# A change to a kernel

A Trainium2 kernel in raw Bass. Each change is traced through the code before it is run; then its result is given, and at the end why.

## The kernel

This version passes the check below.

~~~python
from contextlib import ExitStack
import concourse.bass as bass
from concourse import mybir
F32 = mybir.dt.float32
BF16 = mybir.dt.bfloat16
FP16 = mybir.dt.float16
I32 = mybir.dt.int32
ALU = mybir.AluOpType
ACT = mybir.ActivationFunctionType
AX = mybir.AxisListType
P = 128
PARTS = 3
BANK = 512
CHUNK_E = 8
QUARTERS = 4
ROWS = 125
SELECTED = 14
AHEAD = 10
MADE_AHEAD = 2
HIGH_AT, LOW_AT = 1, 2
LAYER1_AT, LAYER2_AT, LAYER3_AT = 2, 4, 6
def field_order(vocab):
    by_size = sorted(range(len(vocab)), key=lambda f: (vocab[f], f))
    return by_size[:SELECTED] + sorted(by_size[SELECTED:])
def at_least(engine, sem, value):
    if not (isinstance(value, int) and value <= 0):
        engine.wait_ge(sem, value)
def dlrm_tower(nc, ids, ids_by_field, tables, w_inner, dense, w1z, w1d, b1, w2, b2, w3, out):
    B, F = ids.shape
    E = tables[0].shape[1]
    U = w_inner.shape[1]
    KD = dense.shape[0]
    H1 = w1z.shape[1]
    H2 = w2.shape[1]
    M1, M2 = H1 // P, H2 // P
    TILES = B // P
    PAIRS = TILES // 2
    PB = 2 * P
    K = PARTS * F
    CHUNKS = E // CHUNK_E
    CCOLS = CHUNK_E * P
    CQ = CHUNKS // QUARTERS
    EQ = E // QUARTERS
    NS = SELECTED
    NG = F - NS
    GROUPS = NS // 2
    blocks = [tables[j].shape[0] // ROWS for j in range(NS)]
    C = blocks[0]
    assert U == P and K <= P and B % PB == 0 and M1 * PB == 2 * BANK and M2 * PB == BANK
    assert all(tables[j].shape[0] % ROWS == 0 and tables[j].shape[0] <= 2048 for j in range(NS))
    assert all(c == C for c in blocks) and GROUPS == CHUNKS - 1
    with ExitStack() as ctx:
        def sb(name, shape, dt):
            return ctx.enter_context(nc.sbuf_tensor(name, shape, dt))
        def sem(name):
            return ctx.enter_context(nc.semaphore(name))
        def sems(name, n=2):
            return [sem(f"{name}{k}") for k in range(n)]
        scratch = nc.dram_tensor("ids_fp16", [TILES, NS, P], FP16, kind="Internal").ap()
        idx = sb("idx", [P, 2, F], I32)
        emb = sb("emb", [P, 2, NG, E], F32)
        split = sb("split", [P, 2, E, P], BF16)
        moved = sb("moved", [P, 2, E, P], BF16)
        squares = sb("squares", [U, 2, EQ + 1, P], F32)
        table_parts = sb("table_parts", [ROWS, NS, C, PARTS, E], BF16)
        ids_all = sb("ids_all", [P, 2, NS, P], FP16)
        row_int = sb("row_int", [ROWS, C], I32)
        row_of = sb("row_of", [ROWS, C, P], FP16)
        onehot = sb("onehot", [ROWS, 4, 2, C, P], BF16)
        z = sb("z", [U, PB], F32)
        w_rep = sb("w_rep", [K, U], F32)
        w_parts = sb("w_parts", [K, PARTS, U], BF16)
        w1z_sb = sb("w1z_sb", [U, H1], F32)
        w1d_sb = sb("w1d_sb", [KD, H1], F32)
        w2_sb = sb("w2_sb", [P, M1, H2], F32)
        w3_sb = sb("w3_sb", [P, M2], F32)
        b1_sb = sb("b1_sb", [P, M1], F32)
        b2_sb = sb("b2_sb", [P, M2], F32)
        dense_sb = sb("dense_sb", [KD, B], F32)
        h1 = sb("h1", [P, M1, PB], F32)
        h2 = sb("h2", [P, M2, PB], F32)
        y_sb = sb("y_sb", [1, B], F32)
        stage = moved[0:ROWS, :, :, :].rearrange("p k e b -> p (k e b)").bitcast(F32)[:, 0:NS * C * E].rearrange(
            "p (j c e) -> p j c e", j=NS, c=C)
        ids_int = split[0:NS, 0, :, :].rearrange("p e b -> p (e b)").bitcast(I32)[:, 0:B]
        ids_half = split[0:NS, 1, :, :].rearrange("p e b -> p (e b)").bitcast(FP16)[:, 0:B]
        delta = ctx.enter_context(nc.psum_tensor("delta", [P, 2, CCOLS], F32))
        chosen = ctx.enter_context(nc.psum_tensor("chosen", [P, 2, BANK], F32))
        hid = ctx.enter_context(nc.psum_tensor("hid", [P, 2 * BANK], F32))
        hid2 = hid[:, 0:BANK]
        yps = hid[:, BANK:2 * BANK]
        ids_ready = sems("ids_ready")
        ids_int_ready = sem("ids_int_ready")
        ids_half_ready = sem("ids_half_ready")
        ids_scratched = sem("ids_scratched")
        ids_all_ready = sems("ids_all_ready")
        gathered = sems("gathered")
        transposed = sems("transposed")
        rows_counted = sem("rows_counted")
        row_of_ready = sem("row_of_ready")
        table_loaded = sems("table_loaded", GROUPS)
        table_high = sem("table_high")
        table_rest = sem("table_rest")
        table_mid = sem("table_mid")
        table_low = sem("table_low")
        onehot_ready = sem("onehot_ready")
        chosen_ready = sem("chosen_ready")
        chosen_placed = sem("chosen_placed")
        pad_zero = sem("pad_zero")
        w_loaded = sem("w_loaded")
        mlp_loaded = sem("mlp_loaded")
        w_step = sem("w_step")
        high_ready = sem("high_ready")
        rest_ready = sem("rest_ready")
        mid_ready = sem("mid_ready")
        low_ready = sem("low_ready")
        delta_ready = sem("delta_ready")
        squared = sem("squared")
        reduced = sem("reduced")
        hid1_ready = sem("hid1_ready")
        h1_ready = sem("h1_ready")
        hid2_ready = sem("hid2_ready")
        h2_ready = sem("h2_ready")
        y_ready = sem("y_ready")
        y_free = sem("y_free")
        stored = sem("stored")
        gather_gate = sem("gather_gate")
        sync_gate = sem("sync_gate")
        MLP_LOADS = 7
        MAIN = ROWS - ROWS % 16
        block = ctx.enter_context(nc.Block())
        def tile_after(q, k, n):
            return q + (k + n) // 2, (k + n) % 2
        def turn_ahead(q, k, c, n, last):
            d, g = (c + n) // CHUNKS, (c + n) % CHUNKS
            if g == GROUPS or (last and k + d > 1):
                return None
            return (*tile_after(q, k, d), g)
        @block.sync
        def _(sp):
            def load_ids(q, k):
                sp.dma_start(idx[:, k, :], ids[bass.ds(q * PB + k * P, P), :]).then_inc(ids_ready[k], 16)
            def load_ids_all(q, k):
                src = scratch[bass.ds(q * 2 + k, 1), :, :].rearrange("t j b -> (t j b)")
                sp.dma_start(ids_all[:, k, :, :].rearrange("p j b -> p (j b)"),
                             src.partition_broadcast(P)).then_inc(ids_all_ready[k], 16)
            def transpose_tile(q, k):
                sp.wait_ge(low_ready, 2 * q + k + 1)
                sp.sem_inc(sync_gate, 1)
                sp.wait_ge(chosen_placed, (2 * q + k + 1) * GROUPS)
                sp.sem_inc(sync_gate, 1)
                at_least(sp, delta_ready, (2 * q + k - 1) * CHUNKS)
                sp.sem_inc(sync_gate, 1)
                sp.dma_start_transpose(moved[:, k, :, :], split[:, k, :, :].rearrange("b e r -> b (e r)")
                                       ).then_inc(transposed[k], 16)
            def refill(q, k):
                sp.wait_ge(gathered[k], (q + 1) * (16 * NG))
                sp.sem_inc(sync_gate, 1)
                sp.wait_ge(onehot_ready, (2 * q + k + 1) * GROUPS)
                sp.sem_inc(sync_gate, 1)
                load_ids(q + 1, k)
                load_ids_all(q + 1, k)
            def step(q):
                for k in range(2):
                    transpose_tile(q, k)
                    refill(q, k)
            load_ids(0, 0)
            sp.dma_start(ids_int, ids_by_field[0:NS, :]).then_inc(ids_int_ready, 16)
            sp.wait_ge(ids_half_ready, 1)
            sp.dma_start(scratch.rearrange("t j b -> j t b"), ids_half.rearrange("j (t b) -> j t b", b=P)
                         ).then_inc(ids_scratched, 16)
            sp.wait_ge(ids_scratched, 16)
            for k in range(2):
                load_ids_all(0, k)
            load_ids(0, 1)
            for n in range(PARTS):
                sp.dma_start(w_rep[n * F:(n + 1) * F, :], w_inner).then_inc(w_loaded, 16)
            for dst, src in ((w1z_sb[:], w1z), (w1d_sb[:], w1d), (w2_sb[:], w2.rearrange("(k p) n -> p k n", p=P)),
                             (w3_sb[:], w3), (b1_sb[:], b1), (b2_sb[:], b2), (dense_sb[:], dense)):
                sp.dma_start(dst, src).then_inc(mlp_loaded, 16)
            sp.wait_ge(pad_zero, 1)
            step(0)
            with sp.Fori(1, PAIRS - 1) as q:
                step(q)
            for k in range(2):
                transpose_tile(PAIRS - 1, k)
            sp.wait_ge(y_free, PAIRS + 1)
            sp.dma_start(out.rearrange("b n -> n b"), y_sb[:]).then_inc(stored, 16)
            sp.wait_ge(stored, 16)
        @block.gpsimd
        def _(pool):
            def gather_pair(q):
                for k in range(2):
                    pool.wait_ge(ids_ready[k], q * 16 + 16)
                    at_least(pool, low_ready, 2 * q + k - 1)
                    pool.sem_inc(gather_gate, 1)
                    for f in range(NG):
                        nc.gpsimd.indirect_dma_start(
                            emb[:, k, f, :], None, tables[NS + f][:],
                            bass.IndirectOffsetOnAxis(ap=idx[:, k, NS + f:NS + f + 1], axis=0)
                        ).then_inc(gathered[k], 16)
            nc.gpsimd.iota(row_int[:], [[1, C]], base=0, channel_multiplier=C).then_inc(rows_counted, 1)
            gather_pair(0)
            with pool.Fori(1, PAIRS) as q:
                gather_pair(q)
        def gathered_part(k, part):
            at = part * F + NS
            return split[:, k, :, at:at + NG].rearrange("b e f -> b f e")
        @block.scalar
        def _(act):
            def split_high(q, k):
                act.wait_ge(gathered[k], q * (16 * NG) + 16 * NG)
                at_least(act, transposed[k], q * 16)
                nc.scalar.copy(gathered_part(k, 0), emb[:, k, :, :]).then_inc(high_ready, 1)
            def split_mid(q, k):
                act.wait_ge(rest_ready, 2 * q + k + 1)
                nc.scalar.copy(gathered_part(k, 1), emb[:, k, :, :]).then_inc(mid_ready, 1)
            def place_chosen(q, k, g):
                act.wait_ge(chosen_ready, (2 * q + k) * GROUPS + g + 1)
                if g == 0:
                    at_least(act, transposed[k], q * 16)
                dst = split[:, k, :, 0:K].rearrange("b e (n f) -> b f n e", n=PARTS)
                nc.scalar.copy(dst[:, 2 * g:2 * g + 2, :, :],
                               chosen[:, (k + g) % 2, 0:2 * PARTS * E].rearrange("b (j n e) -> b j n e", j=2, n=PARTS)
                               ).then_inc(chosen_placed, 1)
            def square(q, k, c):
                n = (2 * q + k) * CHUNKS + c
                act.wait_ge(delta_ready, n + 1)
                slot = c // CQ % 2
                if c % CQ == 0:
                    at_least(act, reduced, (2 * q + k) * QUARTERS + c // CQ - 1)
                e0 = c % CQ * CHUNK_E
                nc.scalar.activation(squares[:, slot, e0:e0 + CHUNK_E, :].rearrange("u e b -> u (e b)"),
                                     delta[:, c % 2, :], ACT.Square).then_inc(squared, 1)
            def relu1(q):
                act.wait_ge(hid1_ready, q + 1)
                for m in range(M1):
                    nc.scalar.activation(h1[:, m, :], hid[:, m * PB:(m + 1) * PB], ACT.Relu,
                                         bias=b1_sb[:, m:m + 1]).then_inc(h1_ready, 1)
            def relu2(q):
                act.wait_ge(hid2_ready, q + 1)
                for m in range(M2):
                    nc.scalar.activation(h2[:, m, :], hid2[:, m * PB:(m + 1) * PB], ACT.Relu,
                                         bias=b2_sb[:, m:m + 1]).then_inc(h2_ready, 1)
            def copy_y(q):
                act.wait_ge(y_ready, q + 1)
                nc.scalar.copy(y_sb[:, bass.ds(q * PB, PB)], yps[0:1, 0:PB]).then_inc(y_free, 1)
            mlp = {LAYER1_AT: relu1, LAYER2_AT: relu2, LAYER3_AT: copy_y}
            def step(q, first=False, last=False):
                for k in range(2):
                    ahead = not (last and k == 1)
                    for c in range(CHUNKS):
                        if turn := turn_ahead(q, k, c, AHEAD, last):
                            place_chosen(*turn)
                        if not first and k == 0 and c in mlp:
                            mlp[c](q - 1)
                        square(q, k, c)
                        if ahead and c == HIGH_AT:
                            split_high(*tile_after(q, k, 1))
                        if ahead and c == LOW_AT:
                            split_mid(*tile_after(q, k, 1))
            for j in range(NS):
                for rows in (slice(0, MAIN), slice(MAIN, ROWS)):
                    act.dma_start(stage[rows, j, :, :], tables[j].rearrange("(p c) e -> p c e", p=ROWS)[rows, :, :]
                                  ).then_inc(table_loaded[j // 2], 16)
            for g in range(GROUPS + 2):
                if g < GROUPS:
                    act.wait_ge(table_loaded[g], 4 * 16)
                    for j in (2 * g, 2 * g + 1):
                        last = nc.scalar.copy(table_parts[:, j, :, 0, :], stage[:, j, :, :])
                    last.then_inc(table_high, 1)
                if 0 < g <= GROUPS:
                    act.wait_ge(table_rest, g)
                    for j in (2 * g - 2, 2 * g - 1):
                        last = nc.scalar.copy(table_parts[:, j, :, 1, :], stage[:, j, :, :])
                    last.then_inc(table_mid, 1)
                if g == 2:
                    act.wait_ge(pad_zero, 1)
                if g >= 2:
                    place_chosen(0, 0, g - 2)
            split_high(0, 0)
            split_mid(0, 0)
            for n in range(CHUNKS, AHEAD):
                place_chosen(0, 1, n - CHUNKS)
            act.wait_ge(mlp_loaded, 16 * MLP_LOADS)
            act.sem_inc(y_free, 1)
            step(0, first=True)
            with act.Fori(1, PAIRS - 1) as q:
                step(q)
            step(PAIRS - 1, last=True)
            relu1(PAIRS - 1)
            relu2(PAIRS - 1)
            copy_y(PAIRS - 1)
        @block.vector
        def _(dve):
            def split_rest(q, k):
                dve.wait_ge(high_ready, 2 * q + k + 1)
                nc.vector.tensor_tensor(emb[:, k, :, :], emb[:, k, :, :], gathered_part(k, 0),
                                        ALU.subtract).then_inc(rest_ready, 1)
            def split_low(q, k):
                dve.wait_ge(mid_ready, 2 * q + k + 1)
                nc.vector.tensor_tensor(gathered_part(k, 2), emb[:, k, :, :], gathered_part(k, 1),
                                        ALU.subtract).then_inc(low_ready, 1)
            def make_onehot(q, k, g):
                n = (2 * q + k) * GROUPS + g
                if g == 0:
                    dve.wait_ge(ids_all_ready[k], q * 16 + 16)
                at_least(dve, chosen_ready, n - 2)
                for j in (2 * g, 2 * g + 1):
                    last = nc.vector.tensor_tensor(
                        onehot[:, g % 4, j % 2, :, :],
                        ids_all[0:ROWS, k, j, :].unsqueeze(1).to_broadcast([ROWS, C, P]), row_of[:], ALU.is_equal)
                last.then_inc(onehot_ready, 1)
            def reduce_quarter(q, k, r, first=False):
                n = (2 * q + k) * QUARTERS + r
                dve.wait_ge(squared, (2 * q + k) * CHUNKS + (r + 1) * CQ)
                at_least(dve, reduced, n)
                if r == QUARTERS - 1:
                    if not first and k == 0:
                        dve.wait_ge(hid1_ready, q)
                    dst = z[:, k * P:(k + 1) * P]
                else:
                    dst = squares[:, (r + 1) % 2, EQ, :]
                nc.vector.tensor_reduce(dst, squares[:, r % 2, 0:EQ + (r > 0), :].rearrange("u e b -> u b e"),
                                        AX.X, ALU.add).then_inc(reduced, 1)
            def step(q, first=False, last=False):
                for k in range(2):
                    ahead = not (last and k == 1)
                    for c in range(CHUNKS):
                        if turn := turn_ahead(q, k, c, AHEAD + MADE_AHEAD, last):
                            make_onehot(*turn)
                        if ahead and c == HIGH_AT:
                            split_rest(*tile_after(q, k, 1))
                        if ahead and c == LOW_AT:
                            split_low(*tile_after(q, k, 1))
                        if c % CQ == CQ - 1:
                            reduce_quarter(q, k, c // CQ, first)
            dve.wait_ge(ids_int_ready, 16)
            nc.vector.tensor_copy(ids_half, ids_int).then_inc(ids_half_ready, 1)
            dve.wait_ge(rows_counted, 1)
            nc.vector.tensor_copy(row_of[:], row_int[:].unsqueeze(2).to_broadcast([ROWS, C, P])
                                  ).then_inc(row_of_ready, 1)
            dve.wait_ge(row_of_ready, 1)
            dve.wait_ge(ids_scratched, 16)
            nc.vector.memset(split[:, :, :, K:P], 0.0).then_inc(pad_zero, 1)
            for g in range(GROUPS + 1):
                if g < GROUPS:
                    dve.wait_ge(table_high, g + 1)
                    for j in (2 * g, 2 * g + 1):
                        last = nc.vector.tensor_tensor(stage[:, j, :, :], stage[:, j, :, :],
                                                       table_parts[:, j, :, 0, :], ALU.subtract)
                    last.then_inc(table_rest, 1)
                if g > 0:
                    dve.wait_ge(table_mid, g)
                    for j in (2 * g - 2, 2 * g - 1):
                        last = nc.vector.tensor_tensor(table_parts[:, j, :, 2, :], stage[:, j, :, :],
                                                       table_parts[:, j, :, 1, :], ALU.subtract)
                    last.then_inc(table_low, 1)
                    make_onehot(0, 0, g - 1)
            dve.wait_ge(w_loaded, 16 * PARTS)
            done = 0
            for n in range(PARTS):
                nc.vector.tensor_copy(w_parts[:, n, :], w_rep[:]).then_inc(w_step, 1)
                done += 1
                if n < PARTS - 1:
                    dve.wait_ge(w_step, done)
                    nc.vector.tensor_tensor(w_rep[:], w_rep[:], w_parts[:, n, :], ALU.subtract).then_inc(w_step, 1)
                    done += 1
                    dve.wait_ge(w_step, done)
            split_rest(0, 0)
            split_low(0, 0)
            for n in range(CHUNKS, AHEAD + MADE_AHEAD):
                make_onehot(0, 1, n - CHUNKS)
            step(0, first=True)
            with dve.Fori(1, PAIRS - 1) as q:
                step(q)
            step(PAIRS - 1, last=True)
        @block.tensor
        def _(pe):
            def choose(q, k, g):
                n = (2 * q + k) * GROUPS + g
                pe.wait_ge(onehot_ready, n + 1)
                at_least(pe, chosen_placed, n - 1)
                for j in (2 * g, 2 * g + 1):
                    at = j % 2 * PARTS * E
                    for c in range(C):
                        last = nc.tensor.matmul(chosen[:, (k + g) % 2, at:at + PARTS * E], onehot[:, g % 4, j % 2, c, :],
                                                table_parts[:, j, c, :, :].rearrange("p n e -> p (n e)"),
                                                start=(c == 0), stop=(c == C - 1))
                last.then_inc(chosen_ready, 1)
            def product(q, k, c):
                n = (2 * q + k) * CHUNKS + c
                at_least(pe, squared, n - 1)
                for part in range(PARTS):
                    for h in range(CCOLS // BANK):
                        e0 = c * CHUNK_E + h * (BANK // P)
                        last = nc.tensor.matmul(delta[:, c % 2, h * BANK:(h + 1) * BANK], w_parts[:, part, :],
                                                moved[0:K, k, e0:e0 + BANK // P, :].rearrange("r e b -> r (e b)"),
                                                start=(part == 0), stop=(part == PARTS - 1))
                last.then_inc(delta_ready, 1)
            def layer1(q):
                pe.wait_ge(reduced, (q + 1) * (2 * QUARTERS))
                pe.wait_ge(y_free, q + 1)
                for m in range(M1):
                    o = hid[:, m * PB:(m + 1) * PB]
                    nc.tensor.matmul(o, w1z_sb[:, m * P:(m + 1) * P], z[:], start=True, stop=False)
                    last = nc.tensor.matmul(o, w1d_sb[:, m * P:(m + 1) * P], dense_sb[:, bass.ds(q * PB, PB)],
                                            start=False, stop=True)
                last.then_inc(hid1_ready, 1)
            def layer2(q):
                pe.wait_ge(h1_ready, q * M1 + M1)
                for m in range(M2):
                    for j in range(M1):
                        last = nc.tensor.matmul(hid2[:, m * PB:(m + 1) * PB], w2_sb[:, j, m * P:(m + 1) * P],
                                                h1[:, j, :], start=(j == 0), stop=(j == M1 - 1))
                last.then_inc(hid2_ready, 1)
            def layer3(q):
                pe.wait_ge(h2_ready, q * M2 + M2)
                for j in range(M2):
                    last = nc.tensor.matmul(yps[0:1, 0:PB], w3_sb[:, j:j + 1], h2[:, j, :],
                                            start=(j == 0), stop=(j == M2 - 1))
                last.then_inc(y_ready, 1)
            mlp = {LAYER1_AT: layer1, LAYER2_AT: layer2, LAYER3_AT: layer3}
            def step(q, first=False, last=False):
                for k in range(2):
                    for c in range(CHUNKS):
                        if turn := turn_ahead(q, k, c, AHEAD, last):
                            choose(*turn)
                        if not first and k == 0 and c in mlp:
                            mlp[c](q - 1)
                        if c == 0:
                            pe.wait_ge(transposed[k], q * 16 + 16)
                        product(q, k, c)
            for g in range(GROUPS):
                pe.wait_ge(table_low, g + 1)
                choose(0, 0, g)
            for n in range(CHUNKS, AHEAD):
                choose(0, 1, n - CHUNKS)
            pe.wait_ge(w_step, 2 * PARTS - 1)
            pe.wait_ge(mlp_loaded, 16 * MLP_LOADS)
            step(0, first=True)
            with pe.Fori(1, PAIRS - 1) as q:
                step(q)
            step(PAIRS - 1, last=True)
            layer1(PAIRS - 1)
            layer2(PAIRS - 1)
            layer3(PAIRS - 1)
def kernel(**inputs):
    import numpy as np
    import concourse.bacc as bacc
    from concourse.bass_utils import run_bass_kernel_spmd
    nc = bacc.Bacc("TRN2", target_bir_lowering=False, num_devices=1)
    arrays = {}
    def dram(name, a):
        arrays[name] = np.ascontiguousarray(a)
        return nc.dram_tensor(name, a.shape, mybir.dt.from_np(a.dtype), kind="ExternalInput").ap()
    fields = inputs["ids"].shape[1]
    order = field_order([inputs[f"tbl_{f}"].shape[0] for f in range(fields)])
    z_units = inputs["L0_rec_inner_w"].shape[0]
    ids = dram("ids", inputs["ids"][:, order])
    ids_by_field = dram("ids_by_field", inputs["ids"][:, order].T)
    tables = [dram(f"tbl_{f}", inputs[f"tbl_{f}"]) for f in order]
    w_inner = dram("w_inner", inputs["L0_rec_inner_w"][:, order].T)
    dense = dram("dense", inputs["dense_ctx"].T)
    w1z = dram("w1z", inputs["W_top1"][:z_units])
    w1d = dram("w1d", inputs["W_top1"][z_units:])
    b1 = dram("b1", inputs["b_top1"].reshape(-1, P).T)
    w2 = dram("w2", inputs["W_top2"])
    b2 = dram("b2", inputs["b_top2"].reshape(-1, P).T)
    w3 = dram("w3", inputs["W_top3"].reshape(-1, P).T)
    out = nc.dram_tensor("out", (inputs["ids"].shape[0], 1), F32, kind="ExternalOutput").ap()
    dlrm_tower(nc, ids, ids_by_field, tables, w_inner, dense, w1z, w1d, b1, w2, b2, w3, out)
    r = run_bass_kernel_spmd(nc, [arrays], core_ids=[0])
    return r.results[0]["out"]
~~~

## The check

Each version is built for the chip and then run in the instruction-level simulator with its race detector on. The run must end, and the outputs must be finite and agree with the reference within bounds. A version can fail by a data race, a semaphore race, a deadlock, NaN or inf, wrong values, a read of memory that it has not written, or a refusal by the build. The simulator fills memory that was never written with NaN and refuses most reads of bytes that still belong to an earlier tile.

## Change 1, to the kernel above

~~~diff
--- before.py
+++ after.py
@@ -14,8 +14,8 @@
 CHUNK_E = 8
 QUARTERS = 4
 ROWS = 125
-SELECTED = 14
-AHEAD = 10
+SELECTED = 16
+AHEAD = 15
 MADE_AHEAD = 2
 HIGH_AT, LOW_AT = 1, 2
 LAYER1_AT, LAYER2_AT, LAYER3_AT = 2, 4, 6
@@ -25,7 +25,7 @@
 def at_least(engine, sem, value):
     if not (isinstance(value, int) and value <= 0):
         engine.wait_ge(sem, value)
-def dlrm_tower(nc, ids, ids_by_field, tables, w_inner, dense, w1z, w1d, b1, w2, b2, w3, out):
+def dlrm_tower(nc, ids, ids_by_field, selected, tables, w_inner, dense, w1z, w1d, b1, w2, b2, w3, out):
     B, F = ids.shape
     E = tables[0].shape[1]
     U = w_inner.shape[1]
@@ -44,11 +44,16 @@
     NS = SELECTED
     NG = F - NS
     GROUPS = NS // 2
-    blocks = [tables[j].shape[0] // ROWS for j in range(NS)]
-    C = blocks[0]
+    group_tables = [t[j:j + 2] for t in selected for j in range(0, t.shape[0], 2)]
+    blocks = [t.shape[1] // ROWS for t in group_tables]
+    block_at = [2 * sum(blocks[:g]) for g in range(GROUPS + 1)]
+    kinds = sorted(set(blocks))
+    CMAX = max(blocks)
+    MADE_SLOTS = 4
+    BEFORE = MADE_SLOTS - (GROUPS % MADE_SLOTS > 0)
     assert U == P and K <= P and B % PB == 0 and M1 * PB == 2 * BANK and M2 * PB == BANK
-    assert all(tables[j].shape[0] % ROWS == 0 and tables[j].shape[0] <= 2048 for j in range(NS))
-    assert all(c == C for c in blocks) and GROUPS == CHUNKS - 1
+    assert all(t.shape[0] == 2 and t.shape[1] % ROWS == 0 and t.shape[1] <= 2048 for t in group_tables)
+    assert len(group_tables) == GROUPS and CHUNKS - 1 <= GROUPS <= CHUNKS
     with ExitStack() as ctx:
         def sb(name, shape, dt):
             return ctx.enter_context(nc.sbuf_tensor(name, shape, dt))
@@ -62,11 +67,11 @@
         split = sb("split", [P, 2, E, P], BF16)
         moved = sb("moved", [P, 2, E, P], BF16)
         squares = sb("squares", [U, 2, EQ + 1, P], F32)
-        table_parts = sb("table_parts", [ROWS, NS, C, PARTS, E], BF16)
+        table_parts = sb("table_parts", [ROWS, block_at[GROUPS], PARTS, E], BF16)
         ids_all = sb("ids_all", [P, 2, NS, P], FP16)
-        row_int = sb("row_int", [ROWS, C], I32)
-        row_of = sb("row_of", [ROWS, C, P], FP16)
-        onehot = sb("onehot", [ROWS, 4, 2, C, P], BF16)
+        row_int = sb("row_int", [ROWS, len(kinds), CMAX], I32)
+        row_of = sb("row_of", [ROWS, len(kinds), CMAX, P], FP16)
+        onehot = sb("onehot", [ROWS, MADE_SLOTS, 2, CMAX, P], BF16)
         z = sb("z", [U, PB], F32)
         w_rep = sb("w_rep", [K, U], F32)
         w_parts = sb("w_parts", [K, PARTS, U], BF16)
@@ -80,8 +85,14 @@
         h1 = sb("h1", [P, M1, PB], F32)
         h2 = sb("h2", [P, M2, PB], F32)
         y_sb = sb("y_sb", [1, B], F32)
-        stage = moved[0:ROWS, :, :, :].rearrange("p k e b -> p (k e b)").bitcast(F32)[:, 0:NS * C * E].rearrange(
-            "p (j c e) -> p j c e", j=NS, c=C)
+        stage_a = moved[0:ROWS, :, :, :].rearrange("p k e b -> p (k e b)").bitcast(F32).rearrange(
+            "p (n e) -> p n e", e=E)
+        stage_b = squares[0:ROWS, :, :, :].rearrange("p k e b -> p (k e b)").rearrange("p (n e) -> p n e", e=E)
+        in_a = sum(block_at[g + 1] <= 2 * P // 2 for g in range(GROUPS))
+        def stage(g, n=1):
+            if g < in_a:
+                return stage_a[:, block_at[g]:block_at[g + n], :]
+            return stage_b[:, block_at[g] - block_at[in_a]:block_at[g + n] - block_at[in_a], :]
         ids_int = split[0:NS, 0, :, :].rearrange("p e b -> p (e b)").bitcast(I32)[:, 0:B]
         ids_half = split[0:NS, 1, :, :].rearrange("p e b -> p (e b)").bitcast(FP16)[:, 0:B]
         delta = ctx.enter_context(nc.psum_tensor("delta", [P, 2, CCOLS], F32))
@@ -127,13 +138,26 @@
         gather_gate = sem("gather_gate")
         sync_gate = sem("sync_gate")
         MLP_LOADS = 7
+        cuts = {0, 1, 2, 4, in_a, GROUPS} | {sum(t.shape[0] // 2 for t in selected[:n]) for n in range(len(selected))}
+        cuts = sorted(cuts)
+        load_sets = [(a, b - a) for a, b in zip(cuts, cuts[1:])]
+        set_starts = [a for a, _ in load_sets]
         MAIN = ROWS - ROWS % 16
+        def set_tables(g, n):
+            for t in selected:
+                if g < t.shape[0] // 2:
+                    return t[2 * g:2 * (g + n)]
+                g -= t.shape[0] // 2
         block = ctx.enter_context(nc.Block())
         def tile_after(q, k, n):
             return q + (k + n) // 2, (k + n) % 2
+        def mlp_run(q, k):
+            return (q, 0, PB) if k is None else (q + k, k * P, P)
+        def bank_of(k, g):
+            return (k * GROUPS + g) % 2
         def turn_ahead(q, k, c, n, last):
             d, g = (c + n) // CHUNKS, (c + n) % CHUNKS
-            if g == GROUPS or (last and k + d > 1):
+            if g >= GROUPS or (last and k + d > 1):
                 return None
             return (*tile_after(q, k, d), g)
         @block.sync
@@ -184,7 +208,7 @@
                 step(q)
             for k in range(2):
                 transpose_tile(PAIRS - 1, k)
-            sp.wait_ge(y_free, PAIRS + 1)
+            sp.wait_ge(y_free, PAIRS + 2)
             sp.dma_start(out.rearrange("b n -> n b"), y_sb[:]).then_inc(stored, 16)
             sp.wait_ge(stored, 16)
         @block.gpsimd
@@ -196,10 +220,11 @@
                     pool.sem_inc(gather_gate, 1)
                     for f in range(NG):
                         nc.gpsimd.indirect_dma_start(
-                            emb[:, k, f, :], None, tables[NS + f][:],
+                            emb[:, k, f, :], None, tables[f][:],
                             bass.IndirectOffsetOnAxis(ap=idx[:, k, NS + f:NS + f + 1], axis=0)
                         ).then_inc(gathered[k], 16)
-            nc.gpsimd.iota(row_int[:], [[1, C]], base=0, channel_multiplier=C).then_inc(rows_counted, 1)
+            for n, c in enumerate(kinds):
+                nc.gpsimd.iota(row_int[:, n, 0:c], [[1, c]], base=0, channel_multiplier=c).then_inc(rows_counted, 1)
             gather_pair(0)
             with pool.Fori(1, PAIRS) as q:
                 gather_pair(q)
@@ -221,7 +246,7 @@
                     at_least(act, transposed[k], q * 16)
                 dst = split[:, k, :, 0:K].rearrange("b e (n f) -> b f n e", n=PARTS)
                 nc.scalar.copy(dst[:, 2 * g:2 * g + 2, :, :],
-                               chosen[:, (k + g) % 2, 0:2 * PARTS * E].rearrange("b (j n e) -> b j n e", j=2, n=PARTS)
+                               chosen[:, bank_of(k, g), 0:2 * PARTS * E].rearrange("b (j n e) -> b j n e", j=2, n=PARTS)
                                ).then_inc(chosen_placed, 1)
             def square(q, k, c):
                 n = (2 * q + k) * CHUNKS + c
@@ -232,19 +257,22 @@
                 e0 = c % CQ * CHUNK_E
                 nc.scalar.activation(squares[:, slot, e0:e0 + CHUNK_E, :].rearrange("u e b -> u (e b)"),
                                      delta[:, c % 2, :], ACT.Square).then_inc(squared, 1)
-            def relu1(q):
-                act.wait_ge(hid1_ready, q + 1)
+            def relu1(q, k=None):
+                r, _, w = mlp_run(q, k)
+                act.wait_ge(hid1_ready, r + 1)
                 for m in range(M1):
-                    nc.scalar.activation(h1[:, m, :], hid[:, m * PB:(m + 1) * PB], ACT.Relu,
+                    nc.scalar.activation(h1[:, m, 0:w], hid[:, m * PB:m * PB + w], ACT.Relu,
                                          bias=b1_sb[:, m:m + 1]).then_inc(h1_ready, 1)
-            def relu2(q):
-                act.wait_ge(hid2_ready, q + 1)
+            def relu2(q, k=None):
+                r, _, w = mlp_run(q, k)
+                act.wait_ge(hid2_ready, r + 1)
                 for m in range(M2):
-                    nc.scalar.activation(h2[:, m, :], hid2[:, m * PB:(m + 1) * PB], ACT.Relu,
+                    nc.scalar.activation(h2[:, m, 0:w], hid2[:, m * PB:m * PB + w], ACT.Relu,
                                          bias=b2_sb[:, m:m + 1]).then_inc(h2_ready, 1)
-            def copy_y(q):
-                act.wait_ge(y_ready, q + 1)
-                nc.scalar.copy(y_sb[:, bass.ds(q * PB, PB)], yps[0:1, 0:PB]).then_inc(y_free, 1)
+            def copy_y(q, k=None):
+                r, at, w = mlp_run(q, k)
+                act.wait_ge(y_ready, r + 1)
+                nc.scalar.copy(y_sb[:, bass.ds(q * PB + at, w)], yps[0:1, 0:w]).then_inc(y_free, 1)
             mlp = {LAYER1_AT: relu1, LAYER2_AT: relu2, LAYER3_AT: copy_y}
             def step(q, first=False, last=False):
                 for k in range(2):
@@ -254,26 +282,27 @@
                             place_chosen(*turn)
                         if not first and k == 0 and c in mlp:
                             mlp[c](q - 1)
+                        if last and k == 1 and c in mlp:
+                            mlp[c](q, 0)
                         square(q, k, c)
                         if ahead and c == HIGH_AT:
                             split_high(*tile_after(q, k, 1))
                         if ahead and c == LOW_AT:
                             split_mid(*tile_after(q, k, 1))
-            for j in range(NS):
+            for g, n in load_sets:
                 for rows in (slice(0, MAIN), slice(MAIN, ROWS)):
-                    act.dma_start(stage[rows, j, :, :], tables[j].rearrange("(p c) e -> p c e", p=ROWS)[rows, :, :]
-                                  ).then_inc(table_loaded[j // 2], 16)
+                    act.dma_start(stage(g, n)[rows].rearrange("p (j c) e -> p j (c e)", j=2 * n),
+                                  set_tables(g, n).rearrange("j (p c) e -> p j (c e)", p=ROWS)[rows]
+                                  ).then_inc(table_loaded[g], 16)
             for g in range(GROUPS + 2):
                 if g < GROUPS:
-                    act.wait_ge(table_loaded[g], 4 * 16)
-                    for j in (2 * g, 2 * g + 1):
-                        last = nc.scalar.copy(table_parts[:, j, :, 0, :], stage[:, j, :, :])
-                    last.then_inc(table_high, 1)
+                    if g in set_starts:
+                        act.wait_ge(table_loaded[g], 2 * 16)
+                    nc.scalar.copy(table_parts[:, block_at[g]:block_at[g + 1], 0, :], stage(g)).then_inc(table_high, 1)
                 if 0 < g <= GROUPS:
                     act.wait_ge(table_rest, g)
-                    for j in (2 * g - 2, 2 * g - 1):
-                        last = nc.scalar.copy(table_parts[:, j, :, 1, :], stage[:, j, :, :])
-                    last.then_inc(table_mid, 1)
+                    nc.scalar.copy(table_parts[:, block_at[g - 1]:block_at[g], 1, :], stage(g - 1)
+                                   ).then_inc(table_mid, 1)
                 if g == 2:
                     act.wait_ge(pad_zero, 1)
                 if g >= 2:
@@ -281,16 +310,17 @@
             split_high(0, 0)
             split_mid(0, 0)
             for n in range(CHUNKS, AHEAD):
-                place_chosen(0, 1, n - CHUNKS)
+                if turn := turn_ahead(0, 0, 0, n, False):
+                    place_chosen(*turn)
             act.wait_ge(mlp_loaded, 16 * MLP_LOADS)
             act.sem_inc(y_free, 1)
             step(0, first=True)
             with act.Fori(1, PAIRS - 1) as q:
                 step(q)
             step(PAIRS - 1, last=True)
-            relu1(PAIRS - 1)
-            relu2(PAIRS - 1)
-            copy_y(PAIRS - 1)
+            relu1(PAIRS - 1, 1)
+            relu2(PAIRS - 1, 1)
+            copy_y(PAIRS - 1, 1)
         @block.vector
         def _(dve):
             def split_rest(q, k):
@@ -305,11 +335,13 @@
                 n = (2 * q + k) * GROUPS + g
                 if g == 0:
                     dve.wait_ge(ids_all_ready[k], q * 16 + 16)
-                at_least(dve, chosen_ready, n - 2)
-                for j in (2 * g, 2 * g + 1):
+                at_least(dve, chosen_ready, n + 1 - BEFORE)
+                c = blocks[g]
+                for j in range(2):
                     last = nc.vector.tensor_tensor(
-                        onehot[:, g % 4, j % 2, :, :],
-                        ids_all[0:ROWS, k, j, :].unsqueeze(1).to_broadcast([ROWS, C, P]), row_of[:], ALU.is_equal)
+                        onehot[:, g % MADE_SLOTS, j, 0:c, :],
+                        ids_all[0:ROWS, k, 2 * g + j, :].unsqueeze(1).to_broadcast([ROWS, c, P]),
+                        row_of[:, kinds.index(c), 0:c, :], ALU.is_equal)
                 last.then_inc(onehot_ready, 1)
             def reduce_quarter(q, k, r, first=False):
                 n = (2 * q + k) * QUARTERS + r
@@ -337,25 +369,24 @@
                             reduce_quarter(q, k, c // CQ, first)
             dve.wait_ge(ids_int_ready, 16)
             nc.vector.tensor_copy(ids_half, ids_int).then_inc(ids_half_ready, 1)
-            dve.wait_ge(rows_counted, 1)
-            nc.vector.tensor_copy(row_of[:], row_int[:].unsqueeze(2).to_broadcast([ROWS, C, P])
-                                  ).then_inc(row_of_ready, 1)
-            dve.wait_ge(row_of_ready, 1)
-            dve.wait_ge(ids_scratched, 16)
-            nc.vector.memset(split[:, :, :, K:P], 0.0).then_inc(pad_zero, 1)
+            dve.wait_ge(rows_counted, len(kinds))
+            for n, c in enumerate(kinds):
+                nc.vector.tensor_copy(row_of[:, n, 0:c, :], row_int[:, n, 0:c].unsqueeze(2).to_broadcast([ROWS, c, P])
+                                      ).then_inc(row_of_ready, 1)
+            dve.wait_ge(row_of_ready, len(kinds))
             for g in range(GROUPS + 1):
                 if g < GROUPS:
                     dve.wait_ge(table_high, g + 1)
-                    for j in (2 * g, 2 * g + 1):
-                        last = nc.vector.tensor_tensor(stage[:, j, :, :], stage[:, j, :, :],
-                                                       table_parts[:, j, :, 0, :], ALU.subtract)
-                    last.then_inc(table_rest, 1)
+                    nc.vector.tensor_tensor(stage(g), stage(g), table_parts[:, block_at[g]:block_at[g + 1], 0, :],
+                                            ALU.subtract).then_inc(table_rest, 1)
+                if g == 1:
+                    dve.wait_ge(ids_scratched, 16)
+                    nc.vector.memset(split[:, :, :, K:P], 0.0).then_inc(pad_zero, 1)
                 if g > 0:
                     dve.wait_ge(table_mid, g)
-                    for j in (2 * g - 2, 2 * g - 1):
-                        last = nc.vector.tensor_tensor(table_parts[:, j, :, 2, :], stage[:, j, :, :],
-                                                       table_parts[:, j, :, 1, :], ALU.subtract)
-                    last.then_inc(table_low, 1)
+                    before = slice(block_at[g - 1], block_at[g])
+                    nc.vector.tensor_tensor(table_parts[:, before, 2, :], stage(g - 1), table_parts[:, before, 1, :],
+                                            ALU.subtract).then_inc(table_low, 1)
                     make_onehot(0, 0, g - 1)
             dve.wait_ge(w_loaded, 16 * PARTS)
             done = 0
@@ -370,7 +401,8 @@
             split_rest(0, 0)
             split_low(0, 0)
             for n in range(CHUNKS, AHEAD + MADE_AHEAD):
-                make_onehot(0, 1, n - CHUNKS)
+                if turn := turn_ahead(0, 0, 0, n, False):
+                    make_onehot(*turn)
             step(0, first=True)
             with dve.Fori(1, PAIRS - 1) as q:
                 step(q)
@@ -381,12 +413,14 @@
                 n = (2 * q + k) * GROUPS + g
                 pe.wait_ge(onehot_ready, n + 1)
                 at_least(pe, chosen_placed, n - 1)
-                for j in (2 * g, 2 * g + 1):
-                    at = j % 2 * PARTS * E
-                    for c in range(C):
-                        last = nc.tensor.matmul(chosen[:, (k + g) % 2, at:at + PARTS * E], onehot[:, g % 4, j % 2, c, :],
-                                                table_parts[:, j, c, :, :].rearrange("p n e -> p (n e)"),
-                                                start=(c == 0), stop=(c == C - 1))
+                for j in range(2):
+                    at = j * PARTS * E
+                    for c in range(blocks[g]):
+                        last = nc.tensor.matmul(chosen[:, bank_of(k, g), at:at + PARTS * E],
+                                                onehot[:, g % MADE_SLOTS, j, c, :],
+                                                table_parts[:, block_at[g] + j * blocks[g] + c, :, :].rearrange(
+                                                    "p n e -> p (n e)"),
+                                                start=(c == 0), stop=(c == blocks[g] - 1))
                 last.then_inc(chosen_ready, 1)
             def product(q, k, c):
                 n = (2 * q + k) * CHUNKS + c
@@ -398,26 +432,29 @@
                                                 moved[0:K, k, e0:e0 + BANK // P, :].rearrange("r e b -> r (e b)"),
                                                 start=(part == 0), stop=(part == PARTS - 1))
                 last.then_inc(delta_ready, 1)
-            def layer1(q):
-                pe.wait_ge(reduced, (q + 1) * (2 * QUARTERS))
-                pe.wait_ge(y_free, q + 1)
+            def layer1(q, k=None):
+                r, at, w = mlp_run(q, k)
+                pe.wait_ge(reduced, (2 * q + 1 + (k is None or k)) * QUARTERS)
+                pe.wait_ge(y_free, r + 1)
                 for m in range(M1):
-                    o = hid[:, m * PB:(m + 1) * PB]
-                    nc.tensor.matmul(o, w1z_sb[:, m * P:(m + 1) * P], z[:], start=True, stop=False)
-                    last = nc.tensor.matmul(o, w1d_sb[:, m * P:(m + 1) * P], dense_sb[:, bass.ds(q * PB, PB)],
+                    o = hid[:, m * PB:m * PB + w]
+                    nc.tensor.matmul(o, w1z_sb[:, m * P:(m + 1) * P], z[:, at:at + w], start=True, stop=False)
+                    last = nc.tensor.matmul(o, w1d_sb[:, m * P:(m + 1) * P], dense_sb[:, bass.ds(q * PB + at, w)],
                                             start=False, stop=True)
                 last.then_inc(hid1_ready, 1)
-            def layer2(q):
-                pe.wait_ge(h1_ready, q * M1 + M1)
+            def layer2(q, k=None):
+                r, _, w = mlp_run(q, k)
+                pe.wait_ge(h1_ready, r * M1 + M1)
                 for m in range(M2):
                     for j in range(M1):
-                        last = nc.tensor.matmul(hid2[:, m * PB:(m + 1) * PB], w2_sb[:, j, m * P:(m + 1) * P],
-                                                h1[:, j, :], start=(j == 0), stop=(j == M1 - 1))
+                        last = nc.tensor.matmul(hid2[:, m * PB:m * PB + w], w2_sb[:, j, m * P:(m + 1) * P],
+                                                h1[:, j, 0:w], start=(j == 0), stop=(j == M1 - 1))
                 last.then_inc(hid2_ready, 1)
-            def layer3(q):
-                pe.wait_ge(h2_ready, q * M2 + M2)
+            def layer3(q, k=None):
+                r, _, w = mlp_run(q, k)
+                pe.wait_ge(h2_ready, r * M2 + M2)
                 for j in range(M2):
-                    last = nc.tensor.matmul(yps[0:1, 0:PB], w3_sb[:, j:j + 1], h2[:, j, :],
+                    last = nc.tensor.matmul(yps[0:1, 0:w], w3_sb[:, j:j + 1], h2[:, j, 0:w],
                                             start=(j == 0), stop=(j == M2 - 1))
                 last.then_inc(y_ready, 1)
             mlp = {LAYER1_AT: layer1, LAYER2_AT: layer2, LAYER3_AT: layer3}
@@ -428,6 +465,8 @@
                             choose(*turn)
                         if not first and k == 0 and c in mlp:
                             mlp[c](q - 1)
+                        if last and k == 1 and c in mlp:
+                            mlp[c](q, 0)
                         if c == 0:
                             pe.wait_ge(transposed[k], q * 16 + 16)
                         product(q, k, c)
@@ -435,16 +474,17 @@
                 pe.wait_ge(table_low, g + 1)
                 choose(0, 0, g)
             for n in range(CHUNKS, AHEAD):
-                choose(0, 1, n - CHUNKS)
+                if turn := turn_ahead(0, 0, 0, n, False):
+                    choose(*turn)
             pe.wait_ge(w_step, 2 * PARTS - 1)
             pe.wait_ge(mlp_loaded, 16 * MLP_LOADS)
             step(0, first=True)
             with pe.Fori(1, PAIRS - 1) as q:
                 step(q)
             step(PAIRS - 1, last=True)
-            layer1(PAIRS - 1)
-            layer2(PAIRS - 1)
-            layer3(PAIRS - 1)
+            layer1(PAIRS - 1, 1)
+            layer2(PAIRS - 1, 1)
+            layer3(PAIRS - 1, 1)
 def kernel(**inputs):
     import numpy as np
     import concourse.bacc as bacc
@@ -459,7 +499,10 @@
     z_units = inputs["L0_rec_inner_w"].shape[0]
     ids = dram("ids", inputs["ids"][:, order])
     ids_by_field = dram("ids_by_field", inputs["ids"][:, order].T)
-    tables = [dram(f"tbl_{f}", inputs[f"tbl_{f}"]) for f in order]
+    sizes = sorted({inputs[f"tbl_{f}"].shape[0] for f in order[:SELECTED]})
+    selected = [dram(f"selected_{v}", np.stack([inputs[f"tbl_{f}"] for f in order[:SELECTED]
+                                                if inputs[f"tbl_{f}"].shape[0] == v])) for v in sizes]
+    tables = [dram(f"tbl_{f}", inputs[f"tbl_{f}"]) for f in order[SELECTED:]]
     w_inner = dram("w_inner", inputs["L0_rec_inner_w"][:, order].T)
     dense = dram("dense", inputs["dense_ctx"].T)
     w1z = dram("w1z", inputs["W_top1"][:z_units])
@@ -469,6 +512,6 @@
     b2 = dram("b2", inputs["b_top2"].reshape(-1, P).T)
     w3 = dram("w3", inputs["W_top3"].reshape(-1, P).T)
     out = nc.dram_tensor("out", (inputs["ids"].shape[0], 1), F32, kind="ExternalOutput").ap()
-    dlrm_tower(nc, ids, ids_by_field, tables, w_inner, dense, w1z, w1d, b1, w2, b2, w3, out)
+    dlrm_tower(nc, ids, ids_by_field, selected, tables, w_inner, dense, w1z, w1d, b1, w2, b2, w3, out)
     r = run_bass_kernel_spmd(nc, [arrays], core_ids=[0])
     return r.results[0]["out"]
~~~

### Trace

1. Hunks in order.
- Constants: `SELECTED` 14 to 16, `AHEAD` 10 to 15; `MADE_AHEAD` stays 2.
- Tables: `selected` stacks by size; `blocks`, `block_at`, `kinds`, `CMAX`, `MADE_SLOTS`, `BEFORE`; new asserts.
- SBUF: `table_parts`, `row_int`, `row_of`, `onehot` reshaped; staging divided between `moved` and `squares`.
- `cuts`, `load_sets`, `set_tables`; helpers `mlp_run`, `bank_of`; `turn_ahead` tests `g >= GROUPS`.
- Sync: last wait `y_free` is `PAIRS + 2`. Pool: one iota per kind, `tables[f]`.
- Scalar: half-width MLP, tail at `last and k == 1`, set loads, prologue through `turn_ahead`.
- Vector: `make_onehot` waits on `BEFORE`; memset moved to `g == 1`; prologue through `turn_ahead`.
- Tensor: `choose` by block, half-width layers, prologue through `turn_ahead`.
- Host: stacked inputs.

2. Sizes. The passing code asserts `GROUPS == CHUNKS - 1` with 7 groups, so CHUNKS = 8, E = 64, EQ = 16. Now GROUPS = 8, which the new assert permits. The vocabularies and B are not printed, so the SBUF total cannot be formed, nor the evenness of each size class.

3. Staging. `stage_a` has 2·64·128 bf16 = 8192 fp32 per k pair, which is 128 blocks of 64, matching `2 * P // 2`. `stage_b` has 2·17·128 = 4352 fp32, or 68 blocks. Could transposes overwrite the staged data in `moved` too early? `transpose_tile(0, 0)` waits `chosen_placed` ≥ 8, which follows eight `choose` calls, each after `pe.wait_ge(table_low, g + 1)`. `square` writes `squares` only after `delta_ready`, later still. Both are ordered.

4. Loads. Each set issues two DMAs, each +16 on `table_loaded[g]`, and the wait is `2 * 16`, the full count. The Trainium skill's DMA page says only the full count means that all data landed, and that is what is awaited. `cuts` includes `in_a` and the class boundaries, so no set crosses either.

5. Moved memset. It writes `split[:, :, :, K:P]`, which overlaps the aliased `ids_half`; `dve.wait_ge(ids_scratched, 16)` still precedes it. Scalar waits `pad_zero` at g = 2, before its first placement. At g = 1 the vector engine needs `table_high` ≥ 2, from Scalar's g = 1 pass before that wait. There is no cycle.

6. One-hot slots. GROUPS % 4 = 0, so BEFORE = 4 and the wait is `chosen_ready` ≥ n − 3. Slot g % 4 equals n % 4, last read by turn n − 4, which makes the count n − 3. That is exact.

7. Chosen banks. `(k * 8 + g) % 2` is g % 2, the parity of n. `choose` waits `chosen_placed` ≥ n − 1, so turn n − 2 has left that bank. Closed.

8. MLP tail. Before the tail `y_free` has 1 + (PAIRS − 1); the two halves add 2, giving PAIRS + 2, as Sync waits. `layer1(q, 0)` needs `reduced` ≥ (2q + 1)·4, and `layer1(q, 1)` needs (2q + 2)·4. Runs r = PAIRS − 1 and PAIRS agree with `hid1_ready`, `h1_ready`, `hid2_ready`, `h2_ready`. The counts resolve.

9. Lookahead of Scalar and Tensor, n = 15. At c = 0: 15 gives d = 1, g = 7. At c = 1: d = 2, g = 0. At c = 7: 22 gives d = 2, g = 6. The prologue n = 8..14 covers (0, 1, 0..6), so the sequence is unbroken. Could the early placement for tile t + 2 overwrite `split` before tile t is transposed? `place_chosen` at g = 0 waits `transposed[k]` ≥ q·16 with the new q. That line guards it.

10. Lookahead of Vector, n = 15 + 2 = 17. Prologue n = 8..16 covers (0, 1, 0..7), then 16 gives d = 2, g = 0: tile (1, 0), group 0. That call waits `ids_all_ready[0]` ≥ 32, from `refill(0, 0)`. Sync reaches it after `low_ready` ≥ 1 (already issued by Vector), `chosen_placed` ≥ 8 (Scalar's prologue), and `onehot_ready` ≥ 8. Its slot wait needs `chosen_ready` ≥ 13; Tensor's prologue reaches 15. The first trip proceeds.

11. Vector in a step: c = 0 gives 17, d = 2, g = 1; c = 6 gives 23, d = 2, g = 7; c = 7 gives 24, d = 3, g = 0. The old reach was 7 + 12 = 19, d = 2 at most, so d = 3 is new. From k = 0 the target is `tile_after(q, 0, 3)` = (q + 1, 1). From k = 1 it is (q + 2, 0).

12. Middle trip, k = 1, c = 7: `make_onehot(q + 2, 0, 0)` waits `ids_all_ready[0]` ≥ (q + 2)·16 + 16. `refill(q + 1, 0)` supplies it after `low_ready` ≥ 2q + 3 (issued at k = 1, c = 2), `chosen_placed` ≥ (2q + 3)·8 and `delta_ready` ≥ (2q + 1)·8. All come from work already issued. The middle trip is satisfiable.

13. Last loop trip, q = PAIRS − 2, since `Fori(1, PAIRS - 1)` excludes its end. Does a test stop the call for a tile beyond the batch? `turn_ahead` returns None only for `g >= GROUPS` (g is 0) or `last and k + d > 1` (last is False here). So `make_onehot(PAIRS, 0, 0)` is emitted, and its first line is `dve.wait_ge(ids_all_ready[k], q * 16 + 16)`, that is PAIRS·16 + 16.

14. Count the supply. Sync does `load_ids_all(0, 0)` once, then `refill(q, 0)` for q = 0..PAIRS − 2. The last pair runs only `transpose_tile`. That is PAIRS loads, PAIRS·16 in all; the threshold is 16 short and nothing else increments `ids_all_ready[0]`.

15. Consequence. At c = 7 the call precedes `reduce_quarter(q, 1, 3)`, so the vector queue stops there. `reduced` never reaches (PAIRS − 1)·8, `layer1(PAIRS − 2)` on Tensor waits for ever, `y_free` stays short of PAIRS + 2, and Sync never stores.

16. Weighing. The unsatisfied wait is certain on every schedule. Staging, slots, banks and tail counts closed; only the unseen sizes could give a refusal earlier. A deadlock is forecast, with Vector held on ids for a tile that does not exist.

Verdict before the run: it deadlocks (chance of passing: 3 in 100).

### Result

The version deadlocked.

~~~text
DeadlockException: Deadlock detected!
simulate(): machine quiescent with 9 timeline(s) still parked — deadlock:
  The program has branches, so an instruction said to be still to come may never run.
  Core 0: DVE is stuck at I-2827 (FusedRegOps, just before kernel.py:341): ids_all_ready0 (Sem105) is 128 and must be >= 144. Everything found on this core that adds to it has run; SP I-138 (DMACopy, kernel.py:169) is the last in program order.
  Core 0: ACT is stuck at I-883 (Activation, kernel.py:264): hid1_ready (Sem139) is 6 and must be >= 7. PE I-2630 (Matmult, kernel.py:442) would add 1, but comes 8 instructions after I-2622, where PE is stuck; 2 more instructions would add to it.
  Core 0: PE is stuck at I-2622 (EventSemaphore, just before kernel.py:441): reduced (Sem138) is 55 and must be >= 56. DVE I-1171 (TensorReduce, kernel.py:356) adds 1 on each pass of its loop, and DVE is stuck in that loop at I-2827; 15 more instructions would add to it.
  Core 0: PL is stuck at I-2800 (EventSemaphore): barrier_Pool_Activation_PE_DVE_SP_gather (Sem96) is 0 and must be >= 4. SP I-2797 (Drain, just after kernel.py:212) would add 1, but comes 6 instructions after I-180, where SP is stuck; 3 more instructions would add to it.
  Core 0: SP is stuck at I-180 (EventSemaphore, just before
~~~

## Trying a fix

Steps 13 and 14 found it. DVE's `ids_all_ready0` stands at 128 with 144 needed, so PAIRS is 8: eight loads, a ninth awaited. `AHEAD = 15` made the vector reach 7 + 17 = 24. A reach of 23 is needed, so `MADE_AHEAD` gives up one turn and `AHEAD` stays.

~~~diff
--- before.py
+++ after.py
@@ -17,5 +17,5 @@
 SELECTED = 16
 AHEAD = 15
-MADE_AHEAD = 2
+MADE_AHEAD = 1
 HIGH_AT, LOW_AT = 1, 2
 LAYER1_AT, LAYER2_AT, LAYER3_AT = 2, 4, 6
~~~

Vector now looks 16 turns ahead: its prologue covers (0, 1, 0..7), each half step covers exactly the tile two later, and the last pair makes none. Every `refill` has a matching wait. Tensor still chooses a turn made one chunk earlier, and slot waits stay n - 3. No space is added. The risk is a fault hidden in the tail, which the failed run never reached; its counts and z halves close by reading. Chance of passing: 92 in 100.

The patched version passed the check.

The run confirms that the patch cures the fault and that the tail, space and remaining counts pass with it; the patched version was not run on a chip. It gives up one chunk of Vector's lead over Tensor: "Tensor still chooses a turn made one chunk earlier" is loose, since that lead was two chunks. The bound is kept only by the constants: nothing asserts that `CHUNKS - 1 + AHEAD + MADE_AHEAD` stays below `3 * CHUNKS`.

## Why change 1 failed

The rule is in the code: a threshold that exceeds the sum of all the increments its semaphore can get parks the engine on any schedule. Before the change the largest reach was 7 + 12 = 19, so d never passed 2, and from k = 1 that ended in the next pair, which exists on every loop trip. A chip would hang too (not run); the Trainium skill's page on debugging hangs lists unsatisfiable semaphore waits among the causes.

The trace in hindsight. The forecast was right. Steps 11, 13 and 14 decided it: the new d = 3, the guard that does not act while `last` is False, and the supply that falls 16 short. Step 15's `reduced` threshold, (PAIRS − 1)·8, is the value that PE awaits in the message. The result settles that earlier loop trips proceed, as step 12 argued, and that the unseen sizes caused no build refusal. Step 2 left the SBUF total open because the vocabularies are not printed; the build accepted it, and the patched version then passed with the same space.

To carry over. When a lookahead constant grows in a software pipeline, recompute its largest reach at the last chunk of the final loop trip, including any second constant added to it, and check that each turn it reaches there either exists or is stopped by the bounds test, and that the increments of the awaited semaphore add up to the threshold.
